# Rescheduling of setup work, weight splits, first expert rows and prefetch waits across the engines of a two-layer gated attention and mixture-of-experts kernel

A Trainium2 kernel in raw Bass, reviewed for correctness before it was run.

## The reference

~~~python
import numpy as np
import jax
import jax.numpy as jnp
def _softmax(x, axis=-1):
    return jax.nn.softmax(x, axis=axis)
def _gelu(x):
    return jax.nn.gelu(x, approximate=True)
def _silu(x):
    return jax.nn.silu(x)
def _sigmoid(x):
    return jax.nn.sigmoid(x)
def _layernorm(x, axis=-1, eps=1e-05):
    m = jnp.mean(x, axis=axis, keepdims=True)
    v = jnp.var(x, axis=axis, keepdims=True)
    return (x - m) / jnp.sqrt(v + eps)
def _scatter_add(tgt, idx, src, axis=0):
    return tgt.at[idx].add(src)
def _segment_sum(src, seg, n):
    return jax.ops.segment_sum(src, seg, n)
kernel_name = 'mk_flamingo_gated_d2_seqx_r4_02be8a'
def setup_inputs(seed: int=0):
    np.random.seed(seed)
    _w = jnp.asarray
    def _rec_inputs():
        import jax
        import jax.numpy as jnp
        _rk = jax.random.key(seed)
        x = -0.0002928 + 1 * jax.random.normal(jax.random.fold_in(_rk, 1), (4, 512, 256), jnp.float32)
        _lenS = 512 - jax.random.randint(jax.random.fold_in(_rk, 7), (4,), 0, max(1, 512 // 4) + 1, jnp.int32)
        _lenS2 = 64 - jax.random.randint(jax.random.fold_in(_rk, 8), (4,), 0, max(1, 64 // 4) + 1, jnp.int32)
        _ctx_1024P = jax.random.normal(jax.random.fold_in(_rk, 11), (4, 16, 256), jnp.float32)
        _ctx_1024c = jax.random.dirichlet(jax.random.fold_in(_rk, 511), 0.3 * jnp.ones((16,), jnp.float32), (4, 64))
        _ctx_1024t = jnp.einsum('bsk,bkd->bsd', _ctx_1024c, _ctx_1024P)
        _ctx_1024t = _ctx_1024t * jax.lax.rsqrt(jnp.mean(jnp.square(_ctx_1024t)) + 1e-12) * 0.953939
        ctx_1024 = -1.39393e-06 + 0.999914 * (_ctx_1024t + 0.3 * jax.random.normal(jax.random.fold_in(_rk, 611), (4, 64, 256), jnp.float32))
        _g = jax.random.normal(jax.random.fold_in(_rk, 9001), (2, 2), jnp.float32)
        _g = jnp.sign(_g) * jnp.maximum(jnp.abs(_g), 1.0) + (_g == 0) * 1.0
        g_xattn = _g[0]
        g_ffn = _g[1]
        return (x, ctx_1024, g_xattn, g_ffn)
    x, ctx_1024, g_xattn, g_ffn = _rec_inputs()
    def _L0_xattn_setup():
        import jax, jax.numpy as jnp
        import numpy as np
        EMBED_DIM = 256
        NUM_HEADS = 16
        HEAD_DIM = EMBED_DIM // NUM_HEADS
        key = jax.random.key(seed)
        ks = jax.random.split(key, 7)
        B, S, E = (2, 512, EMBED_DIM)
        bound = float(np.sqrt(6.0 / (E + E)))
        mkw = lambda k: jax.random.uniform(k, (E, E), jnp.float32, -bound, bound)
        return {'query': jax.random.normal(ks[0], (B, S, E), jnp.float32), 'key': jax.random.normal(ks[1], (B, S, E), jnp.float32), 'value': jax.random.normal(ks[2], (B, S, E), jnp.float32), 'Wq': mkw(ks[3]), 'Wk': mkw(ks[4]), 'Wv': mkw(ks[5]), 'Wo': mkw(ks[6])}
    _L0_xattn_all = _L0_xattn_setup()
    _L0_xattn_in = {k: v for k, v in _L0_xattn_all.items() if k in ('Wq', 'Wk', 'Wv', 'Wo')}
    del _L0_xattn_all
    def _L0_ffn_setup():
        import jax, jax.numpy as jnp
        import numpy as np
        TOP_K = 2
        key = jax.random.key(seed)
        ks = jax.random.split(key, 6)
        B, S, H, F, E = (4, 512, 256, 1024, 8)
        x = jax.random.normal(ks[0], (B, S, H), dtype=jnp.float32)
        gate_w = jax.random.normal(ks[1], (E, H), dtype=jnp.float32) * 0.02
        W1 = jax.random.normal(ks[2], (E, H, F), dtype=jnp.float32) * (1.0 / np.sqrt(H))
        b1 = jnp.zeros((E, F), dtype=jnp.float32)
        W2 = jax.random.normal(ks[3], (E, F, H), dtype=jnp.float32) * (1.0 / np.sqrt(F))
        b2 = jnp.zeros((E, H), dtype=jnp.float32)
        sW1 = jax.random.normal(ks[4], (H, F), dtype=jnp.float32) * (1.0 / np.sqrt(H))
        sb1 = jnp.zeros((F,), dtype=jnp.float32)
        sW2 = jax.random.normal(ks[5], (F, H), dtype=jnp.float32) * (1.0 / np.sqrt(F))
        sb2 = jnp.zeros((H,), dtype=jnp.float32)
        return {'x': x, 'gate_w': gate_w, 'W1': W1, 'b1': b1, 'W2': W2, 'b2': b2, 'sW1': sW1, 'sb1': sb1, 'sW2': sW2, 'sb2': sb2}
    _L0_ffn_all = _L0_ffn_setup()
    _L0_ffn_in = {k: v for k, v in _L0_ffn_all.items() if k in ('gate_w', 'W1', 'b1', 'W2', 'b2', 'sW1', 'sb1', 'sW2', 'sb2')}
    del _L0_ffn_all
    def _L1_xattn_setup():
        import jax, jax.numpy as jnp
        import numpy as np
        D_MODEL = 256
        N_HEADS = 16
        D_HEAD = D_MODEL // N_HEADS
        LN_EPS = 1e-05
        def layer_norm(x, gamma, beta):
            mu = jnp.mean(x, axis=-1, keepdims=True)
            var = jnp.mean(jnp.square(x - mu), axis=-1, keepdims=True)
            return (x - mu) * jax.lax.rsqrt(var + LN_EPS) * gamma + beta
        key = jax.random.key(seed)
        ks = jax.random.split(key, 8)
        B, T = (4, 512)
        s = 1.0 / np.sqrt(D_MODEL)
        return {'encoder_seq': jax.random.normal(ks[0], (B, T, D_MODEL), jnp.float32), 'decoder_seq': jax.random.normal(ks[1], (B, T, D_MODEL), jnp.float32), 'Wq': jax.random.normal(ks[2], (D_MODEL, D_MODEL), jnp.float32) * s, 'bq': jnp.zeros((D_MODEL,), jnp.float32), 'Wk': jax.random.normal(ks[3], (D_MODEL, D_MODEL), jnp.float32) * s, 'bk': jnp.zeros((D_MODEL,), jnp.float32), 'Wv': jax.random.normal(ks[4], (D_MODEL, D_MODEL), jnp.float32) * s, 'bv': jnp.zeros((D_MODEL,), jnp.float32), 'ln_gamma': jnp.ones((D_MODEL,), jnp.float32), 'ln_beta': jnp.zeros((D_MODEL,), jnp.float32)}
    _L1_xattn_all = _L1_xattn_setup()
    _L1_xattn_in = {k: v for k, v in _L1_xattn_all.items() if k in ('Wq', 'bq', 'Wk', 'bk', 'Wv', 'bv', 'ln_gamma', 'ln_beta')}
    del _L1_xattn_all
    def _L1_ffn_setup():
        import jax, jax.numpy as jnp
        import numpy as np
        DIM, E, K, H = (256, 8, 2, 1024)
        key = jax.random.key(seed)
        ks = jax.random.split(key, 5)
        s_in = 1.0 / np.sqrt(DIM)
        s_h = 1.0 / np.sqrt(H)
        return {'x': jax.random.normal(ks[0], (4, 512, DIM), dtype=jnp.float32), 'Wr': jax.random.normal(ks[1], (DIM, E), dtype=jnp.float32) * s_in, 'W1': jax.random.normal(ks[2], (E, DIM, H), dtype=jnp.float32) * s_in, 'b1': jnp.zeros((E, H), dtype=jnp.float32), 'W2': jax.random.normal(ks[3], (E, H, DIM), dtype=jnp.float32) * s_h, 'b2': jnp.zeros((E, DIM), dtype=jnp.float32)}
    _L1_ffn_all = _L1_ffn_setup()
    _L1_ffn_in = {k: v for k, v in _L1_ffn_all.items() if k in ('Wr', 'W1', 'b1', 'W2', 'b2')}
    del _L1_ffn_all
    return {'x': x, 'ctx_1024': ctx_1024, 'g_xattn': g_xattn, 'g_ffn': g_ffn, 'L0_xattn_Wq': _L0_xattn_in['Wq'], 'L0_xattn_Wk': _L0_xattn_in['Wk'], 'L0_xattn_Wv': _L0_xattn_in['Wv'], 'L0_xattn_Wo': _L0_xattn_in['Wo'], 'L0_ffn_gate_w': _L0_ffn_in['gate_w'], 'L0_ffn_W1': _L0_ffn_in['W1'], 'L0_ffn_b1': _L0_ffn_in['b1'], 'L0_ffn_W2': _L0_ffn_in['W2'], 'L0_ffn_b2': _L0_ffn_in['b2'], 'L0_ffn_sW1': _L0_ffn_in['sW1'], 'L0_ffn_sb1': _L0_ffn_in['sb1'], 'L0_ffn_sW2': _L0_ffn_in['sW2'], 'L0_ffn_sb2': _L0_ffn_in['sb2'], 'L1_xattn_Wq': _L1_xattn_in['Wq'], 'L1_xattn_bq': _L1_xattn_in['bq'], 'L1_xattn_Wk': _L1_xattn_in['Wk'], 'L1_xattn_bk': _L1_xattn_in['bk'], 'L1_xattn_Wv': _L1_xattn_in['Wv'], 'L1_xattn_bv': _L1_xattn_in['bv'], 'L1_xattn_ln_gamma': _L1_xattn_in['ln_gamma'], 'L1_xattn_ln_beta': _L1_xattn_in['ln_beta'], 'L1_ffn_Wr': _L1_ffn_in['Wr'], 'L1_ffn_W1': _L1_ffn_in['W1'], 'L1_ffn_b1': _L1_ffn_in['b1'], 'L1_ffn_W2': _L1_ffn_in['W2'], 'L1_ffn_b2': _L1_ffn_in['b2']}
def reference(x, ctx_1024, g_xattn, g_ffn, L0_xattn_Wq, L0_xattn_Wk, L0_xattn_Wv, L0_xattn_Wo, L0_ffn_gate_w, L0_ffn_W1, L0_ffn_b1, L0_ffn_W2, L0_ffn_b2, L0_ffn_sW1, L0_ffn_sb1, L0_ffn_sW2, L0_ffn_sb2, L1_xattn_Wq, L1_xattn_bq, L1_xattn_Wk, L1_xattn_bk, L1_xattn_Wv, L1_xattn_bv, L1_xattn_ln_gamma, L1_xattn_ln_beta, L1_ffn_Wr, L1_ffn_W1, L1_ffn_b1, L1_ffn_W2, L1_ffn_b2):
    import jax
    import jax.numpy as jnp
    def _L0_xattn_ref(query, key, value, Wq, Wk, Wv, Wo):
        import jax, jax.numpy as jnp
        import numpy as np
        EMBED_DIM = 256
        NUM_HEADS = 16
        HEAD_DIM = EMBED_DIM // NUM_HEADS
        B, L, E = query.shape
        H, D = (NUM_HEADS, HEAD_DIM)
        scale = D ** (-0.5)
        q = (query @ Wq.T).reshape(B, L, H, D) * scale
        k = (key @ Wk.T).reshape(B, -1, H, D)
        v = (value @ Wv.T).reshape(B, -1, H, D)
        scores = jax.nn.sigmoid(jnp.einsum('blhd,bshd->bhls', q, k))
        o = jnp.einsum('bhls,bshd->blhd', scores, v).reshape(B, L, E)
        return o @ Wo.T
    def _L0_ffn_ref(x, gate_w, W1, b1, W2, b2, sW1, sb1, sW2, sb2):
        import jax, jax.numpy as jnp
        import numpy as np
        TOP_K = 2
        B, S, H = x.shape
        E = gate_w.shape[0]
        x_flat = x.reshape(-1, H)
        logits = x_flat @ gate_w.T
        probs = jax.nn.softmax(logits.astype(jnp.float32), axis=-1)
        top_w, sel = jax.lax.top_k(probs, TOP_K)
        top_w = top_w / jnp.sum(top_w, axis=-1, keepdims=True)
        combine = jnp.sum(jax.nn.one_hot(sel, E, dtype=top_w.dtype) * top_w[..., None], axis=1)
        combine = combine.astype(x.dtype)
        h = jax.nn.gelu(jnp.einsum('th,ehf->tef', x_flat, W1) + b1[None], approximate=False)
        y = jnp.einsum('tef,efh->teh', h, W2) + b2[None]
        out = jnp.einsum('teh,te->th', y, combine)
        sh = jax.nn.gelu(x_flat @ sW1 + sb1, approximate=False)
        out = out + sh @ sW2 + sb2
        return out.reshape(B, S, H)
    def _L1_xattn_ref(encoder_seq, decoder_seq, Wq, bq, Wk, bk, Wv, bv, ln_gamma, ln_beta):
        import jax, jax.numpy as jnp
        import numpy as np
        D_MODEL = 256
        N_HEADS = 16
        D_HEAD = D_MODEL // N_HEADS
        LN_EPS = 1e-05
        def layer_norm(x, gamma, beta):
            mu = jnp.mean(x, axis=-1, keepdims=True)
            var = jnp.mean(jnp.square(x - mu), axis=-1, keepdims=True)
            return (x - mu) * jax.lax.rsqrt(var + LN_EPS) * gamma + beta
        B, T_dec, _ = decoder_seq.shape
        T_enc = encoder_seq.shape[1]
        q = (decoder_seq @ Wq.T + bq).reshape(B, T_dec, N_HEADS, D_HEAD)
        k = (encoder_seq @ Wk.T + bk).reshape(B, T_enc, N_HEADS, D_HEAD)
        v = (encoder_seq @ Wv.T + bv).reshape(B, T_enc, N_HEADS, D_HEAD)
        scale = 1.0 / np.sqrt(D_HEAD)
        kv = jnp.einsum('bthd,bthe->bhde', k, v)
        att = jnp.einsum('bqhd,bhde->bqhe', q, kv) * scale
        att = att.reshape(B, T_dec, D_MODEL)
        return layer_norm(att + decoder_seq, ln_gamma, ln_beta)
    def _L1_ffn_ref(x, Wr, W1, b1, W2, b2):
        import jax, jax.numpy as jnp
        import numpy as np
        DIM, E, K, H = (256, 8, 2, 1024)
        batch, seq, dim = x.shape
        x_flat = x.reshape(-1, dim)
        logits = x_flat @ Wr
        w, ind = jax.lax.top_k(logits, K)
        w = jax.nn.softmax(w, axis=-1)
        combine = jnp.einsum('tke,tk->te', jax.nn.one_hot(ind, E, dtype=x.dtype), w)
        def body(acc, params):
            W1e, b1e, W2e, b2e, ce = params
            h = jax.nn.gelu(x_flat @ W1e + b1e, approximate=False)
            y = h @ W2e + b2e
            return (acc + ce[:, None] * y, None)
        out0 = jnp.zeros_like(x_flat)
        out, _ = jax.lax.scan(body, out0, (W1, b1, W2, b2, combine.T))
        return out.reshape(batch, seq, dim)
    x = x + jnp.tanh(g_xattn[0]) * _L0_xattn_ref(_layernorm(x, axis=-1), ctx_1024, ctx_1024, L0_xattn_Wq, L0_xattn_Wk, L0_xattn_Wv, L0_xattn_Wo)
    x = x + jnp.tanh(g_ffn[0]) * _L0_ffn_ref(_layernorm(x, axis=-1), L0_ffn_gate_w, L0_ffn_W1, L0_ffn_b1, L0_ffn_W2, L0_ffn_b2, L0_ffn_sW1, L0_ffn_sb1, L0_ffn_sW2, L0_ffn_sb2)
    x = x + jnp.tanh(g_xattn[1]) * _L1_xattn_ref(ctx_1024, _layernorm(x, axis=-1), L1_xattn_Wq, L1_xattn_bq, L1_xattn_Wk, L1_xattn_bk, L1_xattn_Wv, L1_xattn_bv, L1_xattn_ln_gamma, L1_xattn_ln_beta)
    x = x + jnp.tanh(g_ffn[1]) * _L1_ffn_ref(_layernorm(x, axis=-1), L1_ffn_Wr, L1_ffn_W1, L1_ffn_b1, L1_ffn_W2, L1_ffn_b2)
    return x
_drawn_inputs = setup_inputs
def setup_inputs(seed=0):
    import zlib
    import numpy as np
    out = dict(_drawn_inputs(seed))
    spreads = {'g_ffn': (-1.0, 0.6),
     'L0_ffn_b1': (0.0, 2.0),
     'L0_ffn_b2': (0.0, 0.8),
     'L0_ffn_sb1': (0.0, 0.8),
     'L0_ffn_sb2': (0.0, 0.8),
     'L1_xattn_bq': (0.0, 0.8),
     'L1_xattn_bk': (0.0, 0.8),
     'L1_xattn_bv': (0.0, 0.791),
     'L1_xattn_ln_gamma': (1.0, 0.6),
     'L1_xattn_ln_beta': (0.0, 0.8),
     'L1_ffn_b1': (0.0, 2.0),
     'L1_ffn_b2': (0.0, 0.8)}
    factors = {}
    for name, (base, spread) in spreads.items():
        noise = np.random.default_rng([zlib.crc32(name.encode()), seed]).standard_normal(out[name].shape)
        drawn = base * np.exp(spread * noise) if base else spread * noise
        out[name] = jnp.asarray(drawn.astype(out[name].dtype))
    for name, factor in factors.items():
        out[name] = (out[name] * factor).astype(out[name].dtype)
    return out
~~~

## The kernel before

This version passed the check below.

Parts that the change does not touch are left out, as marked.

~~~python
from contextlib import ExitStack
import numpy as np
import concourse.bass as bass
from concourse import mybir
F32 = mybir.dt.float32
F16 = mybir.dt.float16
BF16 = mybir.dt.bfloat16
I32 = mybir.dt.int32
U8 = mybir.dt.uint8
ACT = mybir.ActivationFunctionType
ALU = mybir.AluOpType
AX = mybir.AxisListType.X
P = 128
B, S, D = 4, 512, 256
SC, H, DH = 64, 16, 16
E, F = 8, 1024
T = B * S
TT = T // P
TB = S // P
DC = D // P
FC = F // P
HP = H // 2
SHARED = E
ROUTED = (2 * T + E * (P - 1)) // P
W_SCALE = 64.0
ROW = 2 * D + 6
M_W2, M_DW, M_E1 = range(3)
EPS = 1e-5
SLOT = 4 * 2048
SRING = 4
RAW = 2
# ... lines 32 to 53 left out
CONST, WHERE = constants()
EARLY = WHERE["ident"][0]
LATE = WHERE["ones"][0]
NAMES = ["x", "ctx_1024", "g_xattn", "g_ffn", "L0_xattn_Wq", "L0_xattn_Wk", "L0_xattn_Wv", "L0_xattn_Wo",
# ... lines 58 to 61 left out
def build(nc, a, const, out):
    with ExitStack() as ctx:
        def sb(name, shape, dt):
            return ctx.enter_context(nc.sbuf_tensor(name, shape, dt))
        def sem(name):
            return ctx.enter_context(nc.semaphore(name))
        def dram(name, shape, dt):
            return nc.dram_tensor(name, shape, dt, kind="Internal").ap()
# ... lines 70 to 179 left out
        bank = [ctx.enter_context(nc.psum_tensor(f"bank{i}", [P, 512], F32)) for i in range(8)]
# ... lines 181 to 253 left out
        AHEAD = 8
        PLACE = 12
# ... lines 256 to 271 left out
        def by_pool(n, u):
            return n == 1 and u >= RAW1 and u % 2 == 1
        def split_done(eng, n, u):
            halves = [(m, v) for m in range(n + 1) for v in range(unit_count[m]) if m < n or v <= u]
            pools = sum(by_pool(m, v) for m, v in halves)
# ... lines 277 to 295 left out
            with eng.Fori(0, (ROUTED - 3) // 2) as t:
                last = body(2 * t + 2, t + 1, 0, None)
                body(2 * t + 3, t + 1, 1, last)
            body(ROUTED - 1, (ROUTED - 1) // 2, 0, None)
        def at_least(j, n):
            return j >= n if isinstance(j, int) else True
        def before_end(j, ahead):
            return j + ahead < ROUTED if isinstance(j, int) else True
        def expert_of(eng, j):
            e = eng.value_load(tile_expert_i[0:1, bass.ds(j, 1)])
            return nc.s_assert_within(e, 0, E - 1, skip_runtime_bounds_check_because="route() clamps the experts to 0 .. E - 1")
        ATTENTION_SPLITS = 4 * 4
        def attention_splits(b):
            at = [ATTENTION_SPLITS * i // (2 * B) for i in range(2 * B + 1)]
            return range(at[2 * b], at[2 * b + 1]), range(at[2 * b + 1], at[2 * b + 2])
        def attention1_splits(b):
            first, count = RAW1, unit_count[1] - RAW1
            return range(first + count * b // B, first + count * (b + 1) // B)
        shared_split_blocks = [*range(0, 10), *range(19, 29)]
        def shared_splits(first, end):
            return [ATTENTION_SPLITS + i for i, m in enumerate(shared_split_blocks) if first <= m < end]
        def attend0_src(w):
            return a[("L0_xattn_Wq", "L0_xattn_Wk", "L0_xattn_Wv", "L0_xattn_Wo", "L1_xattn_Wq", "L1_xattn_Wk",
                      "L1_xattn_Wv")[w]]
        x_rows = a["x"].rearrange("b s d -> (b s) d")
        def batch_of(rows, b):
            return rows[b * S:(b + 1) * S, :].rearrange("(t p) d -> p t d", p=P)
        @block.sync
        def _(sp):
# ... lines 325 to 333 left out
            load_x(0)
            sp.dma_start(few[0:E, 0:F], a["L0_ffn_b1"]).then_inc(in_few, 16)
            sp.dma_start(few[E:E + 1, 0:F], a["L0_ffn_sb1"].rearrange("(a f) -> a f", a=1)).then_inc(in_few, 16)
            sp.dma_start(few[0:E, F:2 * F], a["L1_ffn_b1"]).then_inc(in_few, 16)
            sp.dma_start(gate_rows, a["L0_ffn_gate_w"]).then_inc(in_few, 16)
            sp.dma_start(gate_cols[:, 1, :, :], a["L1_ffn_Wr"].rearrange("(c p) e -> p c e", p=P)).then_inc(in_few, 16)
            sp.dma_start(bq_rows, a["L1_xattn_bq"].rearrange("(c p) -> c p", p=P)).then_inc(in_few, 16)
            load_x(1)
            sp.dma_start(kv1_bias[:, 0, :], a["L1_xattn_bk"].partition_broadcast(P)).then_inc(in_bias, 16)
# ... lines 343 to 349 left out
            def load_unit(n, u):
                if n == 0 and 4 <= u < AHEAD:
                    sp.wait_ge(pe_setup, 4)
                if n == 0 and u >= AHEAD + RAW:
                    split_done(sp, 0, u - RAW)
# ... lines 355 to 370 left out
            def store_kv():
                sp.wait_ge(act_setup, 5)
                sp.wait_ge(dve_setup, 8)
                sp.dma_start(kv_dram, kvm_out).then_inc(kv_stored, 16)
                sp.dma_start(kv_bias_dram, kvb_out).then_inc(kv_stored, 16)
# ... lines 376 to 387 left out
                sp.dma_start(token_rows[n].rearrange("(t p) r -> p t r", p=P), row_words).then_inc(rows_stored[n], 16)
            def store_x(n, b, ready, count):
                sp.wait_ge(ready, count)
                sp.dma_start(batch_of(x_sum[n], b), x_sb[:, TB * b:TB * b + TB, :]).then_inc(x_stored[n][b], 16)
            def biases(n):
                for b in range(B):
                    sp.wait_ge(x_stored[n][b], 16)
                sp.dma_start(b2_rows[:, :, :], a[f"L{n}_ffn_b2"].partition_broadcast(P)).then_inc(b2_in[n], 16)
            def load_ahead():
                sp.wait_ge(s_turned, 2 * B)
                sp.wait_ge(rows_stored[0], 16)
                sp.wait_ge(kv_stored, 32)
                sp.dma_start(kvm.rearrange("p b c e -> p (b c e)"), kv_dram).then_inc(late_in, 16)
                sp.dma_start(kvb.rearrange("p b d -> p (b d)"), kv_bias_dram).then_inc(late_in, 16)
                sp.dma_start(gamma, a["L1_xattn_ln_gamma"].partition_broadcast(P)).then_inc(late_in, 16)
                sp.dma_start(beta, a["L1_xattn_ln_beta"].partition_broadcast(P)).then_inc(late_in, 16)
                sp.dma_start(ones_row, const[0:1, LATE:LATE + P]).then_inc(late_in, 16)
                for u in range(RAW1):
                    load_unit(1, u)
            store_rows(0)
            for u in range(26, 28):
                load_unit(0, u)
            store_kv()
            for u in range(28, unit_count[0]):
                load_unit(0, u)
            for b in range(B):
                store_x(0, b, s_added, TB * (b + 1))
            biases(0)
            load_ahead()
            sp.wait_ge(added[0], 16 * ROUTED)
            for b in range(B):
# ... lines 419 to 430 left out
        def _(pool):
# ... lines 432 to 448 left out
            def gather(n, j, k):
                if at_least(j, 2):
                    pool.wait_ge(rowT_done[n], j - 1)
                    pool.wait_ge(weight_picked[n], j - 1)
                nc.gpsimd.tensor_copy(gather_now[:, k:k + 1], gather_row[:, bass.ds(j, 1)]).then_inc(gather_at_ready[n], 1)
# ... lines 454 to 464 left out
            def ffn_rows(n):
# ... lines 466 to 486 left out
                pool.wait_ge(row_in[1][n], 16 * ((ROUTED + 1) // 2))
            def split(n, u):
                pool.wait_ge(scaled, sum(by_pool(n, v) for v in range(u + 1)))
                nc.gpsimd.tensor_tensor(split_to(n, u, 1), raw_at(n, u), split_to(n, u, 0), ALU.subtract).then_inc(split_lo[1], 1)
# ... lines 491 to 494 left out
            reciprocal_roots(0, 2)
            for b in range(B):
                reciprocal_roots(b + 2, 1)
                for h in range(1, HP, 2):
                    probs_low(HP * b + h)
                if b >= 2:
                    rows(b + 2)
            reciprocal_roots(6, 2)
            rows(6)
            rows(7)
            for m in range(B * FC):
                shared_low(m)
                if m == B * FC - 3:
                    first_rows(0)
            ffn_rows(0)
            pool.wait_ge(beta_ready, 1)
            roots = 2 * B
            reciprocal_roots(roots, 2)
            for b in range(B):
                pool.wait_ge(ln_done, 9 + b)
                nc.gpsimd.tensor_tensor(x_sb[:, TB * b:TB * b + TB, :], x_sb[:, TB * b:TB * b + TB, :],
                                        beta.unsqueeze(1).broadcast_to([P, TB, D]), ALU.add).then_inc(beta_added, 1)
                reciprocal_roots(roots + 2 + 2 * b if b < 2 else roots + 4 + b, 1)
                for u in attention1_splits(b):
                    if by_pool(1, u):
# ... lines 520 to 530 left out
        def _(pe):
# ... lines 532 to 537 left out
            for c in range(DC):
                for t in range(2):
                    m = nc.tensor.transpose(bank[6][:, c * D + t * P:c * D + t * P + P], ctx_in[:, t, c * P:c * P + P], ident)
            m.then_inc(pe_setup, 1)
            def weight_turned(i, w):
                for c in range(DC):
# ... lines 544 to 547 left out
            for w in range(4):
                m = weight_turned(w, w)
            m.then_inc(pe_setup, 1)
            def transposed(s):
                pe.wait_ge(ln_done, s + 1)
# ... lines 553 to 555 left out
                    pe.wait_ge(xlnT_ready, s - 4)
                for c in range(DC):
                    for t in range(TB):
                        m = nc.tensor.transpose(turn_ps(s)[c][:, t * P:t * P + P], normed(s)[:, t, c * P:c * P + P], ident)
                m.then_inc(tp_done, 1)
            transposed(0)
            pe.wait_ge(act_setup, 1)
            pe.wait_ge(dve_setup, 1)
            for o in range(DC):
                for c in range(DC):
                    m = nc.tensor.matmul(bank[2][:, o * D:o * D + D], wT[:, 0, c, o * P:o * P + P], ctxT[:, c, :], start=c == 0, stop=c == DC - 1)
            m.then_inc(pe_setup, 1)
            pe.wait_ge(in_few, 16 * 6)
            for n in range(2):
                ne = E + 1 - n
                for f in range(FC):
                    at = 128 * n + f * ne
                    nc.tensor.transpose(bank[7][:, at:at + ne], b1_rows[n][0:ne, f * P:f * P + P], ident[0:ne, 0:ne])
            for c in range(DC):
                m = nc.tensor.transpose(bank[7][:, 256 + c * E:256 + c * E + E], gate_rows[:, c * P:c * P + P], ident[0:E, 0:E])
            m = nc.tensor.transpose(bank[7][:, 256 + DC * E:256 + DC * E + DC], bq_rows, ident[0:DC, 0:DC])
            m.then_inc(pe_setup, 1)
            pe.wait_ge(act_setup, 3)
            pe.wait_ge(dve_setup, 2)
            for b in range(B):
                for c in range(DC):
                    m = nc.tensor.matmul(bank[6 + b // 2][:, b % 2 * D:b % 2 * D + D], ctxT2[:, c, b, :], wT[:, 1, c, :], start=c == 0, stop=c == DC - 1)
            m.then_inc(pe_setup, 1)
            def product_of_pairs(out, lhs, rhs, first, last):
                nc.tensor.matmul(out, lhs[0], rhs[0], start=first, stop=False)
                nc.tensor.matmul(out, lhs[0], rhs[1], start=False, stop=False)
                return nc.tensor.matmul(out, lhs[1], rhs[0], start=False, stop=last)
            def values(b, c):
                for l in range(2):
                    pe.wait_ge(prob_lo[l], HP // 2 * b + (c + 1) * 2)
                if b:
                    pe.wait_ge(o_ready, DC * (b - 1) + c + 1)
                for lv, lp in ((0, 0), (0, 1), (1, 0)):
                    for i in range(4):
                        h, g = 4 * c + i, 32 * i
# ... lines 596 to 611 left out
                    for c in range(DC):
                        m = product_of_pairs(q_ps[o][:, :], [wq_pair[:, l, c, o * P:o * P + P] for l in range(2)],
                                             [x_pair[:, b, l, c, :] for l in range(2)], c == 0, c == DC - 1)
                m.then_inc(q_done, 1)
            def scores(b, h):
                n = HP * b + h
                if n >= 2:
                    pe.wait_ge(prob_hi, n - 1)
                c, g = h // 4, 32 * (h % 4)
                m = product_of_pairs(s_ps[h % 2][:, :], [k_pair[g:g + 32, l, c, b, :] for l in range(2)],
                                     [q_pair[g:g + 32, l, c, :] for l in range(2)], True, True)
                m.then_inc(score_done, 1)
            pe.wait_ge(dve_setup, 3)
            queries(0)
            pe.wait_ge(dve_setup, 4)
            for b in range(B):
                pe.wait_ge(q_ready, b + 1)
                for h in range(HP):
                    scores(b, h)
                    if h == 0:
                        transposed(b + 1)
                    if h == 2 and b:
                        values(b - 1, 1)
                    if h == 4 and b:
                        project(b - 1)
                    if h == 6 and b < B - 1:
                        queries(b + 1)
                if b == 0:
                    pe.wait_ge(dve_setup, 5)
                values(b, 0)
            values(B - 1, 1)
            project(B - 1)
            def logits(n, s):
                pe.wait_ge(xlnT_ready, s - 3)
# ... lines 646 to 658 left out
            def second_keys(step):
                if step == 0:
                    for w in range(2):
                        for t in range(2):
                            for c in range(DC):
                                m = nc.tensor.matmul(kv_ps[w][:, t * D:t * D + D], ctxT[:, c, t * P:t * P + P], wT1[:, w, c, :], start=c == 0, stop=c == DC - 1)
                    m.then_inc(pe_setup, 1)
                elif step == 1:
                    pe.wait_ge(dve_setup, 6)
                    for b in range(B):
                        r = slice(SC * (b % 2), SC * (b % 2) + SC)
                        for c in range(DC):
                            m = nc.tensor.matmul(s_ps[b % 2][:, (b // 2 * DC + c) * P:(b // 2 * DC + c) * P + P], kv1[r, 0, b // 2, c * P:c * P + P],
                                                 kv1[r, 1, b // 2, c * P:c * P + P], start=True, stop=True)
                    m.then_inc(pe_setup, 1)
                elif step == 2:
                    pe.wait_ge(dve_setup, 7)
                    for b in range(B):
                        for c in range(DC):
                            for e in range(DC):
                                at = c * D + e * P
                                m = nc.tensor.matmul(bank[2 + b][:, at:at + P], w_in[:, 4, e, c * P:c * P + P], kv_block[:, b, e, :], start=True, stop=True)
                    m.then_inc(pe_setup, 1)
                else:
                    pe.wait_ge(act_setup, 5)
                    for b in range(B):
                        for e in range(DC):
                            at = b % 2 * D + e * P
                            m = nc.tensor.matmul(kv_ps[b // 2][:, at:at + P], bq_wide[:, e, :], kv_block[:, b, e, :], start=True, stop=True)
                    m.then_inc(pe_setup, 1)
                    pe.wait_ge(dve_setup, 8)
            def router_counts(n):
                pe.wait_ge(picked_ready, n + 1)
# ... lines 692 to 726 left out
            def shared_down(m):
# ... lines 728 to 730 left out
                for t in range(TB):
                    if f == 0 and b:
                        pe.wait_ge(s_added, TB * (b - 1) + t + 1)
                    hi, lo = (s_pair[:, m % SRING, l, t * P:t * P + P] for l in range(2))
                    if f < FC - 1:
# ... lines 736 to 754 left out
                        shared_down(m - 2)
                    if f == FC - 2 and b < B - 1:
                        shared_turn(2 * b + 2)
                    if m == FC:
                        router_counts(0)
                    if m == 20:
                        row_table(0)
                shared_down(B * FC - 2)
                shared_down(B * FC - 1)
            def ffn(n):
                pe.wait_ge(count_done, n + 1)
                pe.wait_ge(routed, n + 1)
                split_done(pe, n, unit_count[n] - 1)
                if n == 0:
                    pe.wait_ge(s_added, TT)
                def turn(j, q, k):
                    pe.wait_ge(row_in[k][n], 16 * (q + 1))
                    if at_least(j, 2):
                        pe.wait_ge(xT_ready[n], j - 1)
                    for i in range(2 * DC):
                        m = nc.tensor.transpose(xT_ps[k][:, i * P:i * P + P], rows_in[:, k, i * P:i * P + P], ident16[:, :])
                    m.then_inc(rowT_done[n], 1)
                def up(j, q, k):
                    pe.wait_ge(xT_ready[n], j + 1)
                    for half in range(2):
                        if at_least(j, 2):
                            pe.wait_ge(gelu_done[half][n], j - 1)
# ... lines 782 to 818 left out
                        if f and before_end(j, 1):
                            for i in range(len(w1_blocks) * (f - 1) // (FC - 1), len(w1_blocks) * f // (FC - 1)):
                                w1_blocks[i].point(expert_at[1 - k])
                    if at_least(j, 1):
                        down(j - 1, 1 - k, after_block)
                    else:
                        for f in range(FC):
                            after_block(f)
                load_expert(0, 0)
                for i in w1_blocks:
                    i.point(expert_at[0])
                turn(0, 0, 0)
                tile_loop(pe, n, body)
                down(ROUTED - 1, (ROUTED - 1) % 2, lambda f: None)
            pe.wait_ge(in_w1, 16 * 3)
            for w in range(2):
                m = weight_turned(4 + w, 5 + w)
            m.then_inc(pe_setup, 1)
            pe.wait_ge(act_setup, 4)
            router_logits(0, second_keys)
            shared_expert()
            ffn(0)
            pe.wait_ge(late_in, 80)
            pe.wait_ge(y_read[0], ROUTED)
            transposed(8)
# ... lines 844 to 863 left out
        def _(act):
            act.wait_ge(in_bias, 64)
            nc.scalar.activation(gates[:, 0:4], gates[:, 0:4], ACT.Tanh).then_inc(g_ready, 1)
            act.wait_ge(pe_setup, 2)
            for i in range(2):
                m = nc.scalar.activation(wT[:, i, :, :].rearrange("p c o -> p (c o)"), bank[1 + i][:, :], ACT.Copy)
            m.then_inc(act_setup, 1)
            for pair, i in ((wq_pair, 0), (wo_pair, 3)):
                m = nc.scalar.activation(pair[:, 0, :, :].rearrange("p c o -> p (c o)"), bank[i][:, :], ACT.Copy, scale=W_SCALE)
            m.then_inc(act_setup, 1)
            def split(n, u):
                act.wait_ge(in_raw[raw_no(n, u)], raw_loaded(n, u))
                nc.scalar.activation(split_to(n, u, 0), raw_at(n, u), ACT.Copy, scale=W_SCALE).then_inc(split_hi, 1)
                if by_pool(n, u):
                    act.wait_ge(split_hi, unit_no(n, u) + 1)
                    nc.scalar.activation(raw_at(n, u), raw_at(n, u), ACT.Copy, scale=W_SCALE).then_inc(scaled, 1)
            def read_out(s):
                act.wait_ge(tp_done, s + 1)
                nc.scalar.activation(xlnT[:, s % 2, 0, :], tp_ps[0][:, :], ACT.Copy)
                nc.scalar.activation(xlnT[:, s % 2, 1, :], tp_ps[1][:, :], ACT.Copy).then_inc(xlnT_ready, 1)
            def rows(s):
                b = s % B
                act.wait_ge(ln_done, s + 1)
                if s >= 8:
                    act.wait_ge(x_updated, 2 * TT)
                nc.scalar.activation(rows_out[:, TB * b:TB * b + TB, 0:D], xln[:, s % 2, :, :], ACT.Copy).then_inc(rows_hi, 1)
            def turn_logits(n, b, rows_too):
                s = 8 * n + 4 + b
                if b > 1:
                    act.wait_ge(xlnT_used, 4 * n + b - 1)
                if b or n == 0:
                    read_out(s)
                if rows_too:
                    rows(s)
            def x_high(s):
                act.wait_ge(tp_done, s + 1)
                for c in range(DC):
                    nc.scalar.activation(x_pair[:, s, 0, c, :], turn_ps(s)[c][:, :], ACT.Copy).then_inc(x_hi, 1)
            x_high(0)
            act.wait_ge(pe_setup, 4)
            for n in range(2):
                ne = E + 1 - n
                nc.scalar.activation(b1_cols[n][:, :, :].rearrange("p f e -> p (f e)"), bank[7][:, 128 * n:128 * n + FC * ne], ACT.Copy)
            nc.scalar.activation(bq_wide[:, :, :], bank[7][:, 256 + DC * E:256 + DC * E + DC].unsqueeze(2).broadcast_to([P, DC, P]), ACT.Copy)
            nc.scalar.activation(gate_cols[:, 0, :, :].rearrange("p c e -> p (c e)"), bank[7][:, 256:256 + DC * E], ACT.Copy).then_inc(act_setup, 1)
            def q_high(b):
                act.wait_ge(q_done, b + 1)
                for c in range(DC):
                    nc.scalar.activation(q_pair[:, 0, c, :], q_ps[c][:, :], ACT.Copy, scale=1.0 / W_SCALE).then_inc(q_hi, 1)
            def o_high(b, c):
                act.wait_ge(o_done, DC * b + c + 1)
                if b >= 2:
                    act.wait_ge(proj_done, TB * (b - 1))
                nc.scalar.activation(o_pair[b % 2][:, 0, c, :], o_ps[c][:, :], ACT.Copy).then_inc(o_hi, 1)
            q_high(0)
            for b in range(B):
                for h in range(HP):
                    n = HP * b + h
                    act.wait_ge(score_done, n + 1)
                    if n >= 2:
                        act.wait_ge(prob_lo[h % 2], n // 2)
                    nc.scalar.activation(probs[:, n % 2, :], s_ps[h % 2][:, :], ACT.Sigmoid, scale=float(DH) ** -0.5).then_inc(prob_done, 1)
                    if b and h % 4 == 0:
                        act.wait_ge(o_done, DC * (b - 1) + h // 4 + 1)
                    nc.scalar.activation(prob_pair[:, h, 0, :], s_ps[h % 2][:, :], ACT.Sigmoid, scale=float(DH) ** -0.5).then_inc(prob_hi, 1)
                    if h == 0 and b:
                        o_high(b - 1, 0)
                    if h == 1:
                        if b < B - 1:
                            x_high(b + 1)
                        else:
                            turn_logits(0, 0, False)
                    if h == 3 and b:
                        o_high(b - 1, 1)
                    if h in (4, 6):
                        for u in attention_splits(b)[h // 6]:
                            split(0, u)
                if b < B - 1:
                    q_high(b + 1)
                if b >= 2:
                    rows(b + 2)
            for c in range(DC):
                o_high(B - 1, c)
            act.wait_ge(pe_setup, 6)
            for w in range(2):
                m = nc.scalar.activation(wT1[:, w, :, :].rearrange("p c o -> p (c o)"), s_ps[w][:, :], ACT.Copy)
            m.then_inc(act_setup, 1)
            turn_logits(0, 1, False)
            turn_logits(0, 2, True)
            turn_logits(0, 3, True)
            act.wait_ge(pe_setup, 9)
            for b in range(B):
                m = nc.scalar.activation(kvm_out[:, b * 512:b * 512 + 512], bank[2 + b][:, :], ACT.Copy)
            m.then_inc(act_setup, 1)
            def weights_of_experts(n):
                act.wait_ge(diff_ready, n + 1)
                nc.scalar.activation(gate_w[0][:, :], top[0][:, :], ACT.Sigmoid)
                nc.scalar.activation(gate_w[1][:, :], top[0][:, :], ACT.Sigmoid, scale=-1.0).then_inc(sig_ready, 1)
            def shared_expert():
                for m in range(B * FC):
                    b, f = m // FC, m % FC
                    if f == 0:
                        for half in range(2):
                            act.wait_ge(s_turned, 2 * b + half + 1)
                            if half == 0 and b:
                                act.wait_ge(s_up_done, FC * b)
                            nc.scalar.activation(s_xT[:, :, half * 2 * P:(half + 1) * 2 * P], s_xT_ps, ACT.Copy).then_inc(s_xT_ready, 1)
                    act.wait_ge(s_up_done, m + 1)
                    if m >= 2:
# ... lines 973 to 976 left out
                    if m >= SRING:
                        act.wait_ge(s_down_done, m - SRING + 1)
                    nc.scalar.activation(s_pair[:, m % SRING, 0, :], s_hid[:, m % 2, :], ACT.Copy).then_inc(s_hi_done, 1)
                    if m == 2:
                        weights_of_experts(0)
# ... lines 982 to 1016 left out
        def _(dve):
            V = nc.vector
# ... lines 1019 to 1025 left out
            V.tensor_copy(row16[:, :], cst("row"))
            V.tensor_copy(ident16[:, :], ident).then_inc(pad_ready, 1)
            link(V.tensor_copy(before16[:, :], cst("before")))
            dve.wait_ge(pe_setup, 1)
            ctx_ps = bank[6][:, :].rearrange("p (c s) -> p c s", c=DC)
            V.tensor_copy(ctxT[:, :, :], ctx_ps).then_inc(dve_setup, 1)
            for c in range(DC):
                m = V.tensor_copy(ctxT2[:, c, :, :].rearrange("p b (j s) -> p b j s", j=2),
                                  ctx_ps[:, c, :].rearrange("p (b s) -> p b s", b=B).unsqueeze(2).broadcast_to([P, B, 2, SC]))
            m.then_inc(dve_setup, 1)
            def weight_pairs():
                dve.wait_ge(act_setup, 2)
                for pair, i in ((wq_pair, 0), (wo_pair, 3)):
                    m = V.scalar_tensor_tensor(pair[:, 1, :, :].rearrange("p c o -> p (c o)"), bank[i][:, :], W_SCALE,
                                               pair[:, 0, :, :].rearrange("p c o -> p (c o)"), ALU.mult, ALU.subtract)
                m.then_inc(dve_setup, 1)
            def keys():
# ... lines 1043 to 1048 left out
                for c in range(DC):
                    for j in range(2):
                        m = V.scalar_tensor_tensor(k_pair[:, 1, c, :, SC * j:SC * j + SC], kT[:, c, :, :], cst("kmask")[:, j:j + 1],
                                                   k_pair[:, 0, c, :, SC * j:SC * j + SC], ALU.mult, ALU.subtract)
                m.then_inc(dve_setup, 1)
            def head_values():
                dve.wait_ge(pe_setup, 5)
                for b in range(B):
                    m = V.tensor_tensor(v_heads[:, b, :], bank[6 + b // 2][:, b % 2 * D:b % 2 * D + D], cst("vmask"), ALU.mult)
                link(m)
                link(V.tensor_copy(v_pair[:, 0, :, :], v_heads[:, :, :]))
                V.tensor_tensor(v_pair[:, 1, :, :], v_heads[:, :, :], v_pair[:, 0, :, :], ALU.subtract).then_inc(dve_setup, 1)
            def second_keys(step):
                if step == 0:
                    dve.wait_ge(in_bias, 64)
                    dve.wait_ge(pe_setup, 7)
                    for w in range(2):
                        for t in range(2):
                            m = V.tensor_tensor(kv1[:, w, t, :], kv_ps[w][:, t * D:t * D + D], kv1_bias[:, w, :], ALU.add)
                    m.then_inc(dve_setup, 1)
                elif step == 1:
                    dve.wait_ge(pe_setup, 8)
                    for b in range(B):
                        for c in range(DC):
                            at = (b // 2 * DC + c) * P
                            m = V.tensor_tensor(kv_block[:, b, c, :], s_ps[b % 2][:, at:at + P], cst("kvmask"), ALU.mult)
                    m.then_inc(dve_setup, 1)
                else:
                    dve.wait_ge(pe_setup, 10)
                    V.tensor_copy(kvb_out[:, 0:512], kv_ps[0][:, :])
                    V.tensor_copy(kvb_out[:, 512:1024], kv_ps[1][:, :]).then_inc(dve_setup, 1)
            def split(n, u):
                dve.wait_ge(split_hi, unit_no(n, u) + 1)
                V.scalar_tensor_tensor(split_to(n, u, 1), raw_at(n, u), W_SCALE, split_to(n, u, 0), ALU.mult, ALU.subtract).then_inc(split_lo[0], 1)
# ... lines 1083 to 1120 left out
            def add_attention0(b):
# ... lines 1122 to 1125 left out
                dve.wait_ge(x_updated, TB * b + TB)
            def q_low(b):
                for c in range(DC):
                    dve.wait_ge(q_hi, DC * b + c + 1)
# ... lines 1130 to 1134 left out
            def attention0(b):
                number = norm_begin(b + 2)
                for h in range(0, HP, 2):
# ... lines 1138 to 1140 left out
                    if h == 0:
                        if b:
                            o_low(b - 1, 0)
                        if b < B - 1:
                            x_low(b + 1)
                    if h == 2:
                        if b:
                            o_low(b - 1, 1)
                        norm_end(b + 2, number)
                    if h == 4:
                        if b:
                            add_attention0(b - 1)
                        for u in attention_splits(b)[0]:
                            split(0, u)
                    if h == 6:
                        if b < B - 1:
                            q_low(b + 1)
                        for u in attention_splits(b)[1]:
                            split(0, u)
            def wide(ap, n):
                return ap.unsqueeze(2).broadcast_to([P, TT, n])
            def pick_experts(n):
                dve.wait_ge(xlnT_used, 4 * (n + 1))
                V.tensor_copy(lg[:, :, :].rearrange("p t e -> p (t e)"), p_ps[0][:, 0:TT * E]).then_inc(logits_done, 1)
                dve.wait_ge(logits_done, n + 1)
                rev = cst("rev").unsqueeze(1).broadcast_to([P, TT, E])
                for k in range(2):
                    link(V.reduce_max(top[k][:, :], lg[:, :, :], AX))
                    link(V.tensor_tensor(r_a[:, :, :], lg[:, :, :], wide(top[k][:, :], E), ALU.is_equal))
                    link(V.tensor_tensor(r_a[:, :, :], r_a[:, :, :], rev, ALU.mult))
                    link(V.reduce_max(order[k][:, :], r_a[:, :, :], AX))
# ... lines 1172 to 1233 left out
            def shared_result(b):
                if b == 0:
                    dve.wait_ge(in_sb2, 16)
                    link(V.tensor_scalar(sb2_row, sb2_row, gates[:, 2:3], None, ALU.mult))
                V.tensor_tensor(batch(b), batch(b), sb2_row.unsqueeze(1).broadcast_to([P, TB, D]), ALU.add).then_inc(s_biased, 1)
                dve.wait_ge(s_biased, (TB + 1) * b + 1)
                dve.wait_ge(s_down_done, FC * (b + 1))
# ... lines 1241 to 1243 left out
                for t in range(TB):
                    x_tile = x_sb[:, TB * b + t, :]
                    dve.wait_ge(s_biased, (TB + 1) * b + 2 + t)
                    V.scalar_tensor_tensor(x_tile, s_y_ps[t][:, D:2 * D], gates[:, 4:5], x_tile, ALU.mult, ALU.add).then_inc(s_added, 1)
            def ffn(n):
                def turned(j, k):
                    dve.wait_ge(rowT_done[n], j + 1)
                    if at_least(j, 2):
                        dve.wait_ge(up_done[n], 2 * (j - 1))
# ... lines 1253 to 1291 left out
                dve.wait_ge(x_stored[n][1], 16)
                turned(0, 0)
                pick_weight(0, 0)
                tile_loop(dve, n, body)
                result(ROUTED - 1, (ROUTED - 1) // 2, (ROUTED - 1) % 2)
            first = norm_begin(0)
            weight_pairs()
            norm_end(0, first)
            second = norm_begin(1)
            x_low(0)
            keys()
            norm_end(1, second)
            head_values()
            dve.wait_ge(g_ready, 1)
            link(V.tensor_scalar(gates[:, 4:5], gates[:, 2:3], 1.0 / W_SCALE, None, ALU.mult))
            link(V.tensor_scalar(gates[:, 5:6], gates[:, 0:1], 1.0 / W_SCALE, None, ALU.mult))
            q_low(0)
            for b in range(B):
                attention0(b)
            for c in range(DC):
                o_low(B - 1, c)
            third = norm_begin(6)
            add_attention0(B - 1)
            last = norm_begin(7)
            norm_end(6, third)
# ... lines 1317 to 1381 left out
def kernel(**inputs):
# ... lines 1383 to 1386 left out
    for name in NAMES:
        arrays["in_" + name] = np.ascontiguousarray(inputs[name])
        aps[name] = nc.dram_tensor("in_" + name, arrays["in_" + name].shape, F32, kind="ExternalInput").ap()
    arrays["in_const"] = CONST
    const = nc.dram_tensor("in_const", CONST.shape, F32, kind="ExternalInput").ap()
    out = nc.dram_tensor("out", (B, S, D), F32, kind="ExternalOutput").ap()
# ... lines 1393 to 1396 left out
~~~

## The change

The change shortens the start of the kernel and smooths its hand-offs. The small-row transposes and the head-value products leave the setup path and run inside the first batch of attention, and the weight splits are spread one per odd head instead of in pairs. The first routed rows are gathered and transposed earlier, before the last shared-expert results are added. The second layer's prefetch is paced by the progress of the first layer's routed tiles so that it does not compete with the first gathers.

~~~diff
--- before.py
+++ after.py
@@ -304,11 +304,11 @@
         def expert_of(eng, j):
             e = eng.value_load(tile_expert_i[0:1, bass.ds(j, 1)])
             return nc.s_assert_within(e, 0, E - 1, skip_runtime_bounds_check_because="route() clamps the experts to 0 .. E - 1")
         ATTENTION_SPLITS = 4 * 4
-        def attention_splits(b):
-            at = [ATTENTION_SPLITS * i // (2 * B) for i in range(2 * B + 1)]
-            return range(at[2 * b], at[2 * b + 1]), range(at[2 * b + 1], at[2 * b + 2])
+        def attention_splits(b, h):
+            n = HP * b + h
+            return range(ATTENTION_SPLITS * n // (B * HP), ATTENTION_SPLITS * (n + 1) // (B * HP))
         def attention1_splits(b):
             first, count = RAW1, unit_count[1] - RAW1
             return range(first + count * b // B, first + count * (b + 1) // B)
         shared_split_blocks = [*range(0, 10), *range(19, 29)]
@@ -396,14 +396,16 @@
             def load_ahead():
                 sp.wait_ge(s_turned, 2 * B)
                 sp.wait_ge(rows_stored[0], 16)
                 sp.wait_ge(kv_stored, 32)
+                sp.wait_ge(rowT_done[0], 4)
                 sp.dma_start(kvm.rearrange("p b c e -> p (b c e)"), kv_dram).then_inc(late_in, 16)
                 sp.dma_start(kvb.rearrange("p b d -> p (b d)"), kv_bias_dram).then_inc(late_in, 16)
                 sp.dma_start(gamma, a["L1_xattn_ln_gamma"].partition_broadcast(P)).then_inc(late_in, 16)
                 sp.dma_start(beta, a["L1_xattn_ln_beta"].partition_broadcast(P)).then_inc(late_in, 16)
                 sp.dma_start(ones_row, const[0:1, LATE:LATE + P]).then_inc(late_in, 16)
                 for u in range(RAW1):
+                    sp.wait_ge(rowT_done[0], 6 + 2 * u)
                     load_unit(1, u)
             store_rows(0)
             for u in range(26, 28):
                 load_unit(0, u)
@@ -503,9 +505,9 @@
             rows(6)
             rows(7)
             for m in range(B * FC):
                 shared_low(m)
-                if m == B * FC - 3:
+                if m == 26:
                     first_rows(0)
             ffn_rows(0)
             pool.wait_ge(beta_ready, 1)
             roots = 2 * B
@@ -564,24 +566,8 @@
             for o in range(DC):
                 for c in range(DC):
                     m = nc.tensor.matmul(bank[2][:, o * D:o * D + D], wT[:, 0, c, o * P:o * P + P], ctxT[:, c, :], start=c == 0, stop=c == DC - 1)
             m.then_inc(pe_setup, 1)
-            pe.wait_ge(in_few, 16 * 6)
-            for n in range(2):
-                ne = E + 1 - n
-                for f in range(FC):
-                    at = 128 * n + f * ne
-                    nc.tensor.transpose(bank[7][:, at:at + ne], b1_rows[n][0:ne, f * P:f * P + P], ident[0:ne, 0:ne])
-            for c in range(DC):
-                m = nc.tensor.transpose(bank[7][:, 256 + c * E:256 + c * E + E], gate_rows[:, c * P:c * P + P], ident[0:E, 0:E])
-            m = nc.tensor.transpose(bank[7][:, 256 + DC * E:256 + DC * E + DC], bq_rows, ident[0:DC, 0:DC])
-            m.then_inc(pe_setup, 1)
-            pe.wait_ge(act_setup, 3)
-            pe.wait_ge(dve_setup, 2)
-            for b in range(B):
-                for c in range(DC):
-                    m = nc.tensor.matmul(bank[6 + b // 2][:, b % 2 * D:b % 2 * D + D], ctxT2[:, c, b, :], wT[:, 1, c, :], start=c == 0, stop=c == DC - 1)
-            m.then_inc(pe_setup, 1)
             def product_of_pairs(out, lhs, rhs, first, last):
                 nc.tensor.matmul(out, lhs[0], rhs[0], start=first, stop=False)
                 nc.tensor.matmul(out, lhs[0], rhs[1], start=False, stop=False)
                 return nc.tensor.matmul(out, lhs[1], rhs[0], start=False, stop=last)
@@ -620,8 +606,26 @@
                 c, g = h // 4, 32 * (h % 4)
                 m = product_of_pairs(s_ps[h % 2][:, :], [k_pair[g:g + 32, l, c, b, :] for l in range(2)],
                                      [q_pair[g:g + 32, l, c, :] for l in range(2)], True, True)
                 m.then_inc(score_done, 1)
+            def few_rows():
+                pe.wait_ge(in_few, 16 * 6)
+                for n in range(2):
+                    ne = E + 1 - n
+                    for f in range(FC):
+                        at = 128 * n + f * ne
+                        nc.tensor.transpose(bank[7][:, at:at + ne], b1_rows[n][0:ne, f * P:f * P + P], ident[0:ne, 0:ne])
+                for c in range(DC):
+                    m = nc.tensor.transpose(bank[7][:, 256 + c * E:256 + c * E + E], gate_rows[:, c * P:c * P + P], ident[0:E, 0:E])
+                m = nc.tensor.transpose(bank[7][:, 256 + DC * E:256 + DC * E + DC], bq_rows, ident[0:DC, 0:DC])
+                m.then_inc(pe_setup, 1)
+            def head_values():
+                pe.wait_ge(act_setup, 3)
+                pe.wait_ge(dve_setup, 2)
+                for b in range(B):
+                    for c in range(DC):
+                        m = nc.tensor.matmul(bank[6 + b // 2][:, b % 2 * D:b % 2 * D + D], ctxT2[:, c, b, :], wT[:, 1, c, :], start=c == 0, stop=c == DC - 1)
+                m.then_inc(pe_setup, 1)
             pe.wait_ge(dve_setup, 3)
             queries(0)
             pe.wait_ge(dve_setup, 4)
             for b in range(B):
@@ -629,8 +633,12 @@
                 for h in range(HP):
                     scores(b, h)
                     if h == 0:
                         transposed(b + 1)
+                    if h == 0 and not b:
+                        few_rows()
+                    if h == 2 and not b:
+                        head_values()
                     if h == 2 and b:
                         values(b - 1, 1)
                     if h == 4 and b:
                         project(b - 1)
@@ -763,11 +771,8 @@
                 shared_down(B * FC - 1)
             def ffn(n):
                 pe.wait_ge(count_done, n + 1)
                 pe.wait_ge(routed, n + 1)
-                split_done(pe, n, unit_count[n] - 1)
-                if n == 0:
-                    pe.wait_ge(s_added, TT)
                 def turn(j, q, k):
                     pe.wait_ge(row_in[k][n], 16 * (q + 1))
                     if at_least(j, 2):
                         pe.wait_ge(xT_ready[n], j - 1)
@@ -827,8 +832,11 @@
                 load_expert(0, 0)
                 for i in w1_blocks:
                     i.point(expert_at[0])
                 turn(0, 0, 0)
+                split_done(pe, n, unit_count[n] - 1)
+                if n == 0:
+                    pe.wait_ge(s_added, TT)
                 tile_loop(pe, n, body)
                 down(ROUTED - 1, (ROUTED - 1) % 2, lambda f: None)
             pe.wait_ge(in_w1, 16 * 3)
             for w in range(2):
@@ -898,15 +906,8 @@
             def x_high(s):
                 act.wait_ge(tp_done, s + 1)
                 for c in range(DC):
                     nc.scalar.activation(x_pair[:, s, 0, c, :], turn_ps(s)[c][:, :], ACT.Copy).then_inc(x_hi, 1)
-            x_high(0)
-            act.wait_ge(pe_setup, 4)
-            for n in range(2):
-                ne = E + 1 - n
-                nc.scalar.activation(b1_cols[n][:, :, :].rearrange("p f e -> p (f e)"), bank[7][:, 128 * n:128 * n + FC * ne], ACT.Copy)
-            nc.scalar.activation(bq_wide[:, :, :], bank[7][:, 256 + DC * E:256 + DC * E + DC].unsqueeze(2).broadcast_to([P, DC, P]), ACT.Copy)
-            nc.scalar.activation(gate_cols[:, 0, :, :].rearrange("p c e -> p (c e)"), bank[7][:, 256:256 + DC * E], ACT.Copy).then_inc(act_setup, 1)
             def q_high(b):
                 act.wait_ge(q_done, b + 1)
                 for c in range(DC):
                     nc.scalar.activation(q_pair[:, 0, c, :], q_ps[c][:, :], ACT.Copy, scale=1.0 / W_SCALE).then_inc(q_hi, 1)
@@ -914,8 +915,16 @@
                 act.wait_ge(o_done, DC * b + c + 1)
                 if b >= 2:
                     act.wait_ge(proj_done, TB * (b - 1))
                 nc.scalar.activation(o_pair[b % 2][:, 0, c, :], o_ps[c][:, :], ACT.Copy).then_inc(o_hi, 1)
+            def few_columns():
+                act.wait_ge(pe_setup, 4)
+                for n in range(2):
+                    ne = E + 1 - n
+                    nc.scalar.activation(b1_cols[n][:, :, :].rearrange("p f e -> p (f e)"), bank[7][:, 128 * n:128 * n + FC * ne], ACT.Copy)
+                nc.scalar.activation(bq_wide[:, :, :], bank[7][:, 256 + DC * E:256 + DC * E + DC].unsqueeze(2).broadcast_to([P, DC, P]), ACT.Copy)
+                nc.scalar.activation(gate_cols[:, 0, :, :].rearrange("p c e -> p (c e)"), bank[7][:, 256:256 + DC * E], ACT.Copy).then_inc(act_setup, 1)
+            x_high(0)
             q_high(0)
             for b in range(B):
                 for h in range(HP):
                     n = HP * b + h
@@ -932,13 +941,14 @@
                         if b < B - 1:
                             x_high(b + 1)
                         else:
                             turn_logits(0, 0, False)
+                    if h == 1 and not b:
+                        few_columns()
                     if h == 3 and b:
                         o_high(b - 1, 1)
-                    if h in (4, 6):
-                        for u in attention_splits(b)[h // 6]:
-                            split(0, u)
+                    for u in attention_splits(b, h):
+                        split(0, u)
                 if b < B - 1:
                     q_high(b + 1)
                 if b >= 2:
                     rows(b + 2)
@@ -1149,15 +1159,16 @@
                         norm_end(b + 2, number)
                     if h == 4:
                         if b:
                             add_attention0(b - 1)
-                        for u in attention_splits(b)[0]:
-                            split(0, u)
-                    if h == 6:
-                        if b < B - 1:
-                            q_low(b + 1)
-                        for u in attention_splits(b)[1]:
-                            split(0, u)
+                        else:
+                            head_values()
+                    for u in attention_splits(b, h):
+                        split(0, u)
+                    if h == 6 and b < B - 1:
+                        q_low(b + 1)
+                    for u in attention_splits(b, h + 1):
+                        split(0, u)
             def wide(ap, n):
                 return ap.unsqueeze(2).broadcast_to([P, TT, n])
             def pick_experts(n):
                 dve.wait_ge(xlnT_used, 4 * (n + 1))
@@ -1300,9 +1311,8 @@
             second = norm_begin(1)
             x_low(0)
             keys()
             norm_end(1, second)
-            head_values()
             dve.wait_ge(g_ready, 1)
             link(V.tensor_scalar(gates[:, 4:5], gates[:, 2:3], 1.0 / W_SCALE, None, ALU.mult))
             link(V.tensor_scalar(gates[:, 5:6], gates[:, 0:1], 1.0 / W_SCALE, None, ALU.mult))
             q_low(0)
~~~

## The check

The check is the build for the chip, then a run in the instruction-level simulator with its race detector on. The run must end, and the outputs must be finite and agree with the reference within bounds. The ways it can end:

A. it passes
B. a data race: two accesses to the same memory (SBUF, PSUM or DRAM) that nothing orders, a PSUM bank conflict among them
C. a semaphore race: a wait that different increments can meet, or an increment or clear that is not ordered with a wait and can change what the wait sees
D. deadlock or hang: instructions wait on each other for ever, whether the build finds the cycle, the simulator stops, or the run times out
E. NaN or inf turns up in an output or on the way
F. wrong values: finite, but they differ from the reference by more than the check allows
G. a read of memory that was never written or still holds another tile's data, or an access out of bounds
H. the build refuses the kernel: no space, an operand or instruction that the hardware rules do not allow, or a check of the builder such as low-precision accumulation
I. the chip stops the program with an error

## The review, before the run

**Setup counters.** `pe_setup`, `act_setup` and `dve_setup` are each raised by one engine.
- PE still produces 3 (keys), 4 (`few_rows`), 5 (`head_values`).
- ACT still produces 1, 2, 3, with `few_columns` third.
- DVE still produces 4 in `keys()` and 5 in `head_values()`. No number changes meaning.

**Cycle check, batch 0.**
- PE runs `scores(0,0)`, `transposed(1)`, which needs `ln_done` 2 from before `attention0`, then `few_rows`, then `scores(0,1)`.
- ACT at h=1 meets `pe_setup` 4, raises `act_setup` 3 and splits unit 0.
- PE at h=2 passes `act_setup` 3 and raises `pe_setup` 5. DVE reads it at h=4, and PE waits for `dve_setup` 5 only before `values(0, 0)`.
- DVE at h=0 waits for the split of ACT's h=1, which needs `prob_lo` from no head of this batch. The chain is acyclic.
- SP's `pe_setup` 4 wait in `load_unit` now clears later. `load_x(1)` and the `in_few` loads precede it, and `few_rows` does not need batch 2.

**Split counts.** With 16 splits over 32 heads the range is n//2 to (n+1)//2. That is one unit at each odd n, giving 0 to 15 once each. DVE covers h and h+1 per step, in the same order. At h=6 `q_low(b+1)` waits for `q_high`, which follows ACT's split at h=7. That split's load needs at most `split_done` of u-2, which DVE finished at its h=2 step. No cycle.

**Banks 6 and 7.** `few_rows` writes bank 7, ACT reads it, and `act_setup` 3 orders the overwrite. Bank 6 is freed by `dve_setup` 2.
- DVE's `head_values` formerly preceded `q_low(0)`, so `q_ready` also ordered its reads before `transposed(1)`. That cover is gone, and PE now writes bank 7 in `few_rows` and both banks in `head_values` after `transposed(1)`, with no wait for DVE's `x_low(1)`, so `turn_ps(1)` must avoid both banks.
- The definition is not shown. `s_ps` is 4 and 5, because `wT1` is read there after `weight_turned(4 + w, ...)`.
- `queries(0)` was never ordered after the head-value reads, so `q_ps` is not 6 or 7. `kv_ps` looks like 2 and 3, because step 3 waits for the ACT read of banks 2 to 5.
- `turn_ps` sharing `q_ps` fits every wait, with the projection in 6 and 7. That projection first writes after `dve_setup` 5.

**First turn before `s_added`.** `turn(0,0,0)` now writes `xT_ps[0]` while DVE may still read `s_y_ps` for the last batch. This is safe only if they use different banks. The Trainium skill's PSUM page states that engines meeting in one bank and quadrant collide even at disjoint columns. The `dve_setup` 8 wait before the shared expert suggests `s_y_ps` covers 2 and 3, probably 2 to 5, leaving the turn elsewhere. Shared-up banks are already drained, since the last `shared_down` depends on their readers. This place deserves the least trust.

**`first_rows` at m=26.** If Pool blocks there, PE still reaches up-block 28 and ACT block 28, the last entry of `shared_split_blocks`. `row_table(0)` is at 20. `shared_result(2)` needs 24 downs, and 27 are available. The routing chain can finish.

**Prefetch pacing.** `ROUTED` is 39, so `6 + 2 * u` is reachable for u up to 16. `RAW1` is not shown, but SBUF space makes more than 17 units unlikely. `late_in` is consumed on PE after `ffn(0)`. A split of layer 1 before the tile loop would hang, but none is visible. The SP stores that the routed layer needs come before these waits.

**SBUF reuse.** Units 4 to 7 still wait for `pe_setup` 4, after every reader of `few`. Split targets 0 to 15 appear free of setup buffers. `ctxT2` and `wT` live longer now and `v_heads` is used later; no visible alias touches them.

**Numerics.** The arithmetic and dtypes are unchanged.

Chances: A 71, B 13, C 1, D 8, E 1, F 3, G 1, H 2, I 0.

Forecast: A.

## The result

The version passed the check.

## Which parts matter

Each of these was run through the same check:

- the change without its part at lines 568 to 633 (from `pe.wait_ge(in_few, 16 * 6)`) of the kernel before: deadlocked ("DeadlockException: Deadlock detected! / simulate(): machine quiescent with 41 timeline(s) still parked — deadlock: /   core 0 I-302: parked on SemWait { wait: SyncWait { sync_type: semaphore, id: 129, ant_name: Some("var_ready"), wait_mode: sem_ge_imm, wait_value: Some(3), wait_reg: None }, receive_overhead_ns: 35 }")
- the change without its part at lines 767 to 831 (from `split_done(pe, n, unit_count[n] - 1)`) of the kernel before: passed the check

## Why

The version passed, so each place below holds in the run. What needs explaining is which lines hold it.

**Small rows and head values, PE and ACT together.** In the new code the one printed wait between PE's key matmuls and its call of `queries(0)` is `pe.wait_ge(dve_setup, 3)`. It calls `few_rows()` after `scores(0, 0)` and `transposed(1)`, and `head_values()` after `scores(0, 2)`. ACT runs `x_high(0)` and `q_high(0)` first, and `few_columns()` at h=1.
- `few_columns` waits for `pe_setup` 4, which `few_rows` raises after head 0.
- PE's `head_values` waits for `act_setup` 3, which `few_columns` raises one head before PE needs it.

The run without the part at lines 568 to 633 shows that the ACT move needs the PE move. In that mix PE keeps the old order, so `pe.wait_ge(act_setup, 3)` stands before `queries(0)`. ACT has the new order, so `q_high(0)`, with `act.wait_ge(q_done, b + 1)`, stands before `few_columns()`. PE waits for the third `act_setup`, which ACT raises only after `q_done` 1. ACT waits for that `q_done`, which PE raises only in `queries(0)`.

The one parked instruction printed waits for `var_ready` at 3. This fits a bystander: DVE stands in `q_low(0)` on `q_hi`, so `norm_begin(2)` is never reached. The bodies of `reciprocal_roots` and `norm_begin` are not printed, so that link is an inference.

**DVE head values.** They now run at h=4 of batch 0, after `dve.wait_ge(pe_setup, 5)`. PE raises that after head 2. PE's `pe.wait_ge(dve_setup, 5)` stands before `values(0, 0)`, after all eight heads, so DVE has time to arrive. Without the `else: head_values()` branch the fifth `dve_setup` would be missing there and PE should hang (not run).

**Banks 6 and 7.** `act_setup` 3 orders ACT's reads of bank 7 before the head-value matmuls, and `dve_setup` 2 frees bank 6. `transposed(1)` no longer follows DVE's head-value reads. A clean race detector fits `turn_ps(1)` avoiding those banks, but the definition is not printed.

**Weight splits.** The range gives one unit at each odd head, 0 to 15 once each. ACT and DVE walk them in the same order. At h=6 DVE runs `q_low(b + 1)` before the unit of head 7. ACT splits that unit before `q_high(b + 1)`, and its load waits at most for the splits up to two units earlier, which DVE has done by its h=2 step, so `q_low` is not blocked by a split that DVE owes.

**First turn.** PE now runs `turn(0, 0, 0)` before `split_done` and `s_added`. Both orders pass: the run without this part passed too. So the early turn is safe in the simulated schedule and is not needed for correctness. The layout of `xT_ps` against `s_y_ps` is not printed.

**Paced prefetch.** PE raises `rowT_done[0]` once per turn, 39 times. SP's waits at 4 and at `6 + 2 * u` were met. SP passes `store_rows(0)`, `store_x` and `biases(0)` before them, and PE's printed wait for `late_in` comes after `ffn(0)`. A threshold above 39 would stop SP for ever (not run).

**Not settled.** Whether the pacing waits, the split spreading and `if m == 26` are each needed with the rest of the change, and what margin each has, is open.

## On a chip

The race detector and the simulated schedule were clean, but whether the moves save time on a chip is not shown by anything printed. The Trainium skill's VectorE page describes a hang that an instruction whose own two SBUF tensor inputs start in different quadrants can cause together with a later Vector instruction when no wait stands between them; the moved head-value and split instructions have new neighbours, and the start partitions of several operands are not printed, so the printed lines alone do not settle that point.

## The review in hindsight

The forecast was right, and the cycle check of batch 0 decided it. It placed `few_rows` after `scores(0,0)`, `few_columns` at ACT's h=1 and `head_values` at h=2, and found each producer ahead of its waiter. The deadlock of the run without the PE part confirms that this was a place where order matters: with PE's old order the same chain closes on `act_setup` 3 and `q_done` 1. The review did not say that the ACT move needs the PE move.

It gave the least trust to the first turn before `s_added`. The version passed with the turn early, and also with the waits left in their old place. The doubt was fair, since the bank definitions are among the lines left out, but its answer ("probably 2 to 5") was inferred from waits and no run confirms the bank numbers.

The bound on `RAW1` was also a guess from space, not a count. The pass bears it out only as far as the waits being reachable.

## What to carry to other kernels

When setup work is moved later on one engine, list what its partner engine now does before answering, and check whether both sides must move together: here the ACT move without the PE move deadlocked. In a deadlock report the printed waiter may be a bystander, so follow the chain from it back to the engines that wait on each other. When a move removes an order that other work relied on, check each PSUM bank that the order covered, since engines meeting in one bank and quadrant collide whatever columns they touch.
